# A change to a kernel

A Trainium2 kernel in raw Bass. Each change is traced through the code before it is run; then its result is given, and at the end why.

## The inputs

The reference program's inputs, by name, type and shape:

~~~text
x: float32 [128, 32, 256]
cond_2048: float32 [128, 256]
L0_cond_W_ih: float32 [256, 768]
L0_cond_W_hh: float32 [256, 768]
L0_cond_b_ih: float32 [768]
L0_cond_b_hh: float32 [768]
L0_ffn_w_gate_up: float32 [2048, 256]
L0_ffn_w_proj: float32 [256, 1024]
~~~

## The kernel

This version passes the check below. Parts that the changes do not touch are left out, as marked.

~~~python
from contextlib import ExitStack
import concourse.bass as bass
from concourse import mybir
ALU = mybir.AluOpType
ACT = mybir.ActivationFunctionType
F32 = mybir.dt.float32
F32R = mybir.dt.float32r
BF16 = mybir.dt.bfloat16
P = 128
KD = 2
GS = 4
QG = 64
EPS = 2.0 ** -23
# ... lines 14 to 20 stand in the diff
    B, T, D = x.shape
    H = w_proj.shape[1]
# ... lines 23 to 28 stand in the diff
            return ctx.enter_context(nc.sbuf_tensor(name, shape, dt))
        def psum(name, shape):
            return ctx.enter_context(nc.psum_tensor(name, shape, F32))
        def sem(name):
            return ctx.enter_context(nc.semaphore(name))
        ps_rz = psum("ps_rz", [P, 512])
        ps_n = psum("ps_n", [P, 512])
        ps_gate = psum("ps_gate", [P, 2, 512])
        ps_up = psum("ps_up", [P, 512])
        ps_out = psum("ps_out", [P, GS, D])
        ps_tr = psum("ps_tr", [P, KD, 2, P])
        x_all = sb("x_all", [P, T, D])
        x_in = sb("x_in", [P, 2, D])
        xT_hi = sb("xT_hi", [P, 2, KD, P], F32R)
        xT_lo = sb("xT_lo", [P, 2, KD, P], F32R)
        wi = sb("wi", [P, KD, G3])
        wh = sb("wh", [P, KD, G3])
        wi_hi = sb("wi_hi", [P, KD, G3], F32R)
# ... lines 47 to 53 stand in the diff
        ones = sb("ones", [P, 1])
        rz = sb("rz", [P, 2 * D])
        r_hn = sb("r_hn", [P, D])
        n_pre = sb("n_pre", [P, D])
        n_act = sb("n_act", [P, D])
        omz = sb("omz", [P, D])
        zh = sb("zh", [P, D])
        omz_n = sb("omz_n", [P, D])
        h_nat = sb("h_nat", [P, 2, D])
        new_hi = sb("new_hi", [P, KD, GS - 1, P], F32R)
        new_lo = sb("new_lo", [P, KD, GS - 1, P], F32R)
        grp_hi = sb("grp_hi", [P, KD, GS, P], F32R)
        grp_lo = sb("grp_lo", [P, KD, GS, P], F32R)
        wgu = sb("wgu", [P, 2 * HT, D])
        wpj = sb("wpj", [P, KD, H])
        wguT = sb("wguT", [P, KD, 2 * H], F32R)
        wpT = sb("wpT", [P, HT, D], F32R)
        q_abs = sb("q_abs", [P, 2, 512], BF16)
        q_sign = sb("q_sign", [P, 2, 512], BF16)
        q_ones = sb("q_ones", [P, P], BF16)
        sg = sb("sg", [P, 2, 512])
        gsg = sb("gsg", [P, 2, 512])
        hid = sb("hid", [P, 2, 512])
        hid_hi = sb("hid_hi", [P, RING, 512], F32R)
        hid_lo = sb("hid_lo", [P, RING, 512], F32R)
        hid_sq = sb("hid_sq", [P, 2, 512])
        sq_sum = sb("sq_sum", [P, 512])
        ms = sb("ms", [P, GS])
        inv = sb("inv", [P, GS])
        minus_half = sb("minus_half", [P, GS])
        o_st = sb("o_st", [P, GS, D])
# ... lines 85 to 91 stand in the diff
                                                  ("ld_x0", "ld_xr", "ld_c", "ld_wi", "ld_wh", "ld_b"))
# ... lines 93 to 103 stand in the diff
        r_hn_ok, n_pre_ok, zh_ok, omz_n_ok, h_ok, h_lo, x_lo = (
            sem(n) for n in ("r_hn_ok", "n_pre_ok", "zh_ok", "omz_n_ok", "h_ok", "h_lo", "x_lo"))
        grp_hi_ok, grp_lo_ok = sem("grp_hi_ok"), sem("grp_lo_ok")
        gate, up = sem("gate"), sem("up")
        sg_ok, hid_hi_ok, hid_sq_ok = sem("sg_ok"), sem("hid_hi_ok"), sem("hid_sq_ok")
        gsg_ok, hid_ok, hid_lo_ok = sem("gsg_ok"), sem("hid_ok"), sem("hid_lo_ok")
        sq_added = sem("sq_added")
        down, sq_tok, ms_ok, inv_ok, o_ok, stored = (
            sem(n) for n in ("down", "sq_tok", "ms_ok", "inv_ok", "o_ok", "stored"))
        def state(hi_lo, s):
            new, grp = (new_hi, grp_hi) if hi_lo == "hi" else (new_lo, grp_lo)
            return new[:, :, s, :] if s < GS - 1 else grp[:, :, s, :]
        units = [("gu", k, r) for r in (0, HT) for k in range(KD)]
        units += [("gu", k, r) for r in (4, HT + 4) for k in range(KD)]
        units += [("pj", 0, j) for j in range(0, HT, 2)]
        NU = len(units)
        unit_load = {0: 0, HT: 1, 4: 2, HT + 4: 3}
        def unit_dst(u):
            kind, k, r = units[u]
            if kind == "gu":
                return wguT[:, k, r * P:(r + 4) * P]
            return wpT[:, r:r + 2, :].rearrange("p j d -> p (j d)")
# ... lines 126 to 139 stand in the diff
                sp.wait_ge(o_ok, G + 1)
                sp.dma_start(out[:, bass.ts(G, GS), :], o_st[:]).then_inc(stored, 16)
            with sp.Fori(0, NG) as G:
                store(G)
            sp.wait_ge(stored, 16 * NG)
        @block.gpsimd
        def _(pool):
            nc.gpsimd.memset(ident[:], 0.0).then_inc(zeroed, 1)
            nc.gpsimd.memset(f32(pick[:]), 0.0).then_inc(zeroed, 1)
            nc.gpsimd.memset(f32(bias[:]), 0.0).then_inc(zeroed, 1)
            nc.gpsimd.memset(q_ones[:], 0.0).then_inc(zeroed, 1)
            pool.wait_ge(zeroed, 4)
            nc.gpsimd.affine_select(out=ident[:], in_=ident[:], compare_op=ALU.not_equal, fill=1.0,
                                    base=0, pattern=[[-1, P]], channel_multiplier=1).then_inc(consts, 1)
            nc.gpsimd.memset(ones[:], 1.0).then_inc(consts, 1)
            nc.gpsimd.memset(minus_half[:], -0.5).then_inc(consts, 1)
            parts = [f32(pick[row:row + 1, :]) for row in (0, 32)]
            parts += [q_ones[h * QG:(h + 1) * QG, h * QG:(h + 1) * QG] for h in range(P // QG)]
            for n, part in enumerate(parts):
                pool.wait_ge(consts, 3 + n)
# ... lines 160 to 187 stand in the diff
                                        ALU.add).then_inc(q_mag_ok, 1)
            def tile(G, j):
                n = 8 * G + j
                pool.wait_ge(hid_hi_ok, n + 1)
                nc.gpsimd.tensor_tensor(hid_lo[:, j % RING], hid[:, j % 2], f32(hid_hi[:, j % RING]),
                                        ALU.subtract).then_inc(hid_lo_ok, 1)
                if j:
                    pool.wait_ge(hid_sq_ok, n + 1)
                    if j > 1:
                        pool.wait_ge(sq_added, 7 * G + j - 1)
                    nc.gpsimd.tensor_tensor(sq_sum[:], sq_sum[:], hid_sq[:, j % 2],
                                            ALU.add).then_inc(sq_added, 1)
            def finish(G):
                pool.wait_ge(ms_ok, G + 1)
                nc.gpsimd.tensor_tensor(inv[:], ms[:], minus_half[:], ALU.pow).then_inc(inv_ok, 1)
            def iteration(g, carry):
                if carry:
                    tile(g - 2, 7)
                    finish(g - 2)
                for j in range(HT - 1):
                    tile(g - 1, j)
            iteration(1, False)
            with pool.Fori(2, NG) as g:
                iteration(g, True)
            iteration(NG, True)
            tile(NG - 1, 7)
            finish(NG - 1)
        @block.scalar
        def _(act):
            act.dma_start(h_nat[:, 1, :], cond).then_inc(ld_c, 16)
            act.dma_start(wh[:], w_hh.rearrange("(k p) n -> p k n", p=P)).then_inc(ld_wh, 16)
            def rz_gates(t):
                act.wait_ge(rz_sum, t + 1)
                nc.scalar.activation(rz[:], ps_rz[:], ACT.Sigmoid).then_inc(rz_ok, 1)
            def n_gate(t):
                act.wait_ge(n_pre_ok, t + 1)
                nc.scalar.activation(n_act[:], n_pre[:], ACT.Tanh).then_inc(n_ok, 1)
            def state_hi(t, s):
                act.wait_ge(hT, t + 2)
                nc.scalar.copy(state("hi", s), ps_tr[:, :, 0, :]).then_inc(h_hi, 1)
            def input_hi(t, b):
                act.wait_ge(xT, t + 1)
                nc.scalar.copy(xT_hi[:, b], ps_tr[:, :, 1, :]).then_inc(x_hi, 1)
            def stage(t, b):
                nc.scalar.copy(x_in[:, b, :], x_all[:, t, :]).then_inc(x_in_ok, 1)
            def silu_part(G, j):
                act.wait_ge(gate, 8 * G + j + 1)
                nc.scalar.activation(sg[:, j % 2], ps_gate[:, j % 2], ACT.Sigmoid).then_inc(sg_ok, 1)
            def hidden_parts(G, j):
                act.wait_ge(hid_ok, 8 * G + j + 1)
                nc.scalar.copy(hid_hi[:, j % RING], hid[:, j % 2]).then_inc(hid_hi_ok, 1)
                if j == 0:
                    if not (isinstance(G, int) and G == 0):
                        act.wait_ge(sq_tok, G)
                    nc.scalar.activation(sq_sum[:], hid[:, 0], ACT.Square).then_inc(hid_sq_ok, 1)
                    return
                if j >= 3:
                    act.wait_ge(sq_added, 7 * G + j - 2)
# ... lines 246 to 273 stand in the diff
                    t = GS * g + s
                    last = isinstance(g, int) and g == NG - 1
                    if ffn and s:
                        if s < 3:
                            hidden_parts(g - 1, 2 * s - 1)
                        else:
                            hidden_parts(g - 1, 5)
                    elif carry:
# ... lines 282 to 296 stand in the diff
                            silu_part(g - 1, 7)
                    if gru:
                        state_hi(t, s)
# ... lines 300 to 308 stand in the diff
                            silu_part(g - 1, 2 * s + 1)
                    if gru and not (last and s >= 1):
# ... lines 311 to 318 stand in the diff
                iteration(g, True, True, True)
            iteration(NG - 1, True, True, True)
            iteration(NG, False, True, True)
            hidden_parts(NG - 1, 7)
        @block.vector
        def _(dve):
            def candidate(t, s):
                dve.wait_ge(rz_ok, t + 1)
                dve.wait_ge(n_sum, t + 1)
                nc.vector.tensor_tensor(r_hn[:], rz[:, 0:D], ps_n[:, D:2 * D], ALU.mult).then_inc(r_hn_ok, 1)
                dve.wait_ge(r_hn_ok, t + 1)
                nc.vector.tensor_tensor(n_pre[:], r_hn[:], ps_n[:, 0:D], ALU.add).then_inc(n_pre_ok, 1)
                nc.vector.tensor_scalar(omz[:], rz[:, D:2 * D], -1.0, 1.0, ALU.mult, ALU.add)
                nc.vector.tensor_tensor(zh[:], rz[:, D:2 * D], h_nat[:, (s + 1) % 2, :],
                                        ALU.mult).then_inc(zh_ok, 1)
            def new_state(t, s):
                dve.wait_ge(n_ok, t + 1)
                dve.wait_ge(zh_ok, t + 1)
                nc.vector.tensor_tensor(omz_n[:], omz[:], n_act[:], ALU.mult).then_inc(omz_n_ok, 1)
                dve.wait_ge(omz_n_ok, t + 1)
                nc.vector.tensor_tensor(h_nat[:, s % 2, :], omz_n[:], zh[:], ALU.add).then_inc(h_ok, 1)
            def state_lo(t, s):
                dve.wait_ge(h_hi, t + 2)
                nc.vector.tensor_tensor(state("lo", s), ps_tr[:, :, 0, :], f32(state("hi", s)),
                                        ALU.subtract).then_inc(h_lo, 1)
            def input_lo(t, b):
                dve.wait_ge(x_hi, t + 1)
                nc.vector.tensor_tensor(xT_lo[:, b], ps_tr[:, :, 1, :], f32(xT_hi[:, b]),
                                        ALU.subtract).then_inc(x_lo, 1)
            def gated(G, j):
                dve.wait_ge(sg_ok, 8 * G + j + 1)
                nc.vector.tensor_tensor(gsg[:, j % 2], sg[:, j % 2], ps_gate[:, j % 2],
                                        ALU.mult).then_inc(gsg_ok, 1)
            def hidden(G, j):
                n = 8 * G + j
                dve.wait_ge(gsg_ok, n + 1)
                dve.wait_ge(up, n + 1)
                if not (isinstance(G, int) and n < 2):
                    dve.wait_ge(hid_sq_ok, n - 1)
                    dve.wait_ge(hid_lo_ok, n - 1)
                nc.vector.tensor_tensor(hid[:, j % 2], gsg[:, j % 2], ps_up[:], ALU.mult).then_inc(hid_ok, 1)
            def mean_square(G):
                dve.wait_ge(sq_tok, G + 1)
                nc.vector.tensor_scalar(ms[:], ps_gate[:, 1, 0:GS], 1.0 / H, EPS, ALU.mult,
                                        ALU.add).then_inc(ms_ok, 1)
            def rows_out(G):
                dve.wait_ge(down, G + 1)
                dve.wait_ge(inv_ok, G + 1)
                if not (isinstance(G, int) and G == 0):
                    dve.wait_ge(stored, 16 * G)
                for s in range(GS):
                    last = nc.vector.scalar_tensor_tensor(
                        out=o_st[:, s, :], in0=ps_out[:, s, :], scalar=inv[:, s:s + 1],
                        in1=x_all[:, GS * G + s, :], op0=ALU.mult, op1=ALU.add)
                last.then_inc(o_ok, 1)
# ... lines 374 to 401 stand in the diff
                    last = isinstance(g, int) and g == NG - 1
                    if ffn and s:
                        gated(g - 1, 2 * s - 1)
                        hidden(g - 1, 2 * s - 1)
                    if gru:
                        candidate(t, s)
                        if not (last and s >= 2):
# ... lines 409 to 417 stand in the diff
                            hidden(g - 1, 2 * s)
                        if s == 3:
                            gated(g - 1, 7)
                            hidden(g - 1, 7)
                    if carry and s == 0:
                        mean_square(g - 2)
                    if gru:
                        state_lo(t, s)
# ... lines 426 to 440 stand in the diff
            with dve.Fori(2, NG - 1) as g:
                iteration(g, True, True, True)
            iteration(NG - 1, True, True, True)
            iteration(NG, False, True, True)
            mean_square(NG - 1)
            rows_out(NG - 1)
        @block.tensor
        def _(pe):
            def add_bias(bank, c):
                pe.matmul(bank[:], pick[:], bias[:, c:c + 512], start=True, stop=False)
            def three_passes(dst, hi, lo, w_hi, w_lo, cols, stop):
                for k in range(KD):
                    pe.matmul(dst, hi[:, k, :], w_hi[:, k, cols], start=False, stop=False)
                    pe.matmul(dst, hi[:, k, :], w_lo[:, k, cols], start=False, stop=False)
                for k in range(KD):
                    mm = pe.matmul(dst, lo[:, k, :], w_hi[:, k, cols], start=False, stop=stop and k == KD - 1)
                return mm
            def input_rz(t, b):
                if not (isinstance(t, int) and t == 0):
                    pe.wait_ge(rz_ok, t)
                pe.wait_ge(x_lo, t + 1)
                add_bias(ps_rz, 0)
                three_passes(ps_rz[:], xT_hi[:, b], xT_lo[:, b], wi_hi, wi_lo, slice(0, 512), False)
            def input_n(t, b):
                if not (isinstance(t, int) and t == 0):
                    pe.wait_ge(n_pre_ok, t)
                add_bias(ps_n, 512)
                three_passes(ps_n[:, 0:D], xT_hi[:, b], xT_lo[:, b], wi_hi, wi_lo, slice(512, G3), False)
            def state_product(t, s):
                hi, lo = state("hi", (s - 1) % GS), state("lo", (s - 1) % GS)
                pe.wait_ge(h_hi, t + 1)
                cols = slice(0, 512)
                for k in range(KD):
                    pe.matmul(ps_rz[:], hi[:, k, :], wh_hi[:, k, cols], start=False, stop=False)
                    pe.matmul(ps_rz[:], hi[:, k, :], wh_lo[:, k, cols], start=False, stop=False)
                pe.wait_ge(h_lo, t + 1)
                for k in range(KD):
                    mm = pe.matmul(ps_rz[:], lo[:, k, :], wh_hi[:, k, cols], start=False, stop=(k == KD - 1))
                mm.then_inc(rz_sum, 1)
                three_passes(ps_n[:, D:2 * D], hi, lo, wh_hi, wh_lo, slice(512, G3), True).then_inc(n_sum, 1)
            def transpose_input(t, b, src):
                for k in range(KD):
                    mm = pe.transpose(ps_tr[:, k, 1, :], src[:, k * P:(k + 1) * P], ident[:])
                mm.then_inc(xT, 1)
            def transpose_state(t, s):
                pe.wait_ge(h_ok, t + 1)
                if not (isinstance(t, int) and t >= T - 2):
                    pe.wait_ge(x_lo, t + 3)
                for k in range(KD):
                    mm = pe.transpose(ps_tr[:, k, 0, :], h_nat[:, s % 2, k * P:(k + 1) * P], ident[:])
                mm.then_inc(hT, 1)
            def hidden_product(bank, G, j, row_tile, signal):
                for k in range(KD):
                    w = wguT[:, k, row_tile * P:(row_tile + 1) * P]
                    for i, part in enumerate((grp_hi, grp_lo)):
                        mm = pe.matmul(bank, w, part[:, k].rearrange("p s b -> p (s b)"),
                                       start=(k == 0 and i == 0), stop=(k == KD - 1 and i == 1))
                mm.then_inc(signal, 1)
            def gate_product(G, j):
                n = 8 * G + j
                if j == 0:
                    pe.wait_ge(grp_hi_ok, G + 1)
                    pe.wait_ge(grp_lo_ok, G + 1)
                if j == 1 and not (isinstance(G, int) and G == 0):
                    pe.wait_ge(ms_ok, G)
                if not (isinstance(G, int) and n < 2):
                    pe.wait_ge(gsg_ok, n - 1)
                hidden_product(ps_gate[:, j % 2], G, j, j, gate)
            def up_product(G, j):
                n = 8 * G + j
                if not (isinstance(G, int) and n < 1):
# ... lines 512 to 518 stand in the diff
                    for s in range(GS):
                        mm = pe.matmul(ps_out[:, s, :], part[:, j % RING, s * P:(s + 1) * P], wpT[:, j, :],
                                       start=(j == 0 and s % 2 == 0 and part is hid_hi),
                                       stop=(j == HT - 1 and part is hid_lo), skip_group_check=True)
                if j == HT - 1:
                    mm.then_inc(down, 1)
            def token_squares(G):
                pe.wait_ge(sq_added, 7 * (G + 1))
                pe.wait_ge(gsg_ok, 8 * (G + 1))
                for s in range(GS):
                    mm = pe.matmul(ps_gate[:, 1, s:s + 1], sq_sum[:, s * P:(s + 1) * P], ones[:],
                                   start=True, stop=True)
                mm.then_inc(sq_tok, 1)
            def q_transpose(u):
                kind, k, r = units[u]
                b = u % 2
                pe.wait_ge(ld_w[unit_load[r] if kind == "gu" else 4], 16)
                if u >= 2:
                    pe.wait_ge(q_sign_ok, u - 1)
                for i in range(4):
                    src = wgu[:, r + i, k * P:(k + 1) * P] if kind == "gu" else \
                        wpj[:, i % 2, (r + i // 2) * P:(r + i // 2 + 1) * P]
                    mm = pe.transpose(ps_gate[:, b, i * P:(i + 1) * P], src, ident[:])
                mm.then_inc(q_tr, 1)
            def q_group_sums(u):
                b = u % 2
                pe.wait_ge(q_abs_ok, u + 1)
                if u >= 2:
                    pe.wait_ge(q_mean_ok, u - 1)
                pe.matmul(ps_out[:, 2 * b:2 * b + 2, :].rearrange("p a d -> p (a d)"), q_ones[:], q_abs[:, b],
                          start=True, stop=True).then_inc(q_sum, 1)
            def ffn_item(g, item):
                kind, j = item[0], int(item[1:] or 0)
                if kind == "G":
                    gate_product(g - 1, j)
                elif kind == "U":
                    up_product(g - 1, j)
                elif kind == "D":
                    down_product(g - 1, j)
                elif kind == "C":
                    down_product(g - 2, j)
                else:
                    token_squares(g - 2)
            def iteration(g, gru, ffn, carry, prep=False):
                for s in range(GS):
                    t = GS * g + s
                    last = isinstance(g, int) and g == NG - 1
                    if gru:
                        state_product(t, s)
                        if not (last and s >= 2):
# ... lines 569 to 577 stand in the diff
                                input_rz(t + 1, (s + 1) % 2)
                        elif ffn and (carry or item[0] not in "CS"):
# ... lines 580 to 619 stand in the diff
def kernel(**inputs):
    import numpy as _np
    import concourse.bacc as _bacc
    from concourse import mybir as _mybir
    from concourse.bass_utils import run_bass_kernel_spmd as _run
    nc = _bacc.Bacc("TRN2", target_bir_lowering=False, num_devices=1)
    arrays, args = {}, []
    for name in _INS:
        a = _np.ascontiguousarray(inputs[name])
        arrays[f"in_{name}_dram"] = a
        args.append(nc.dram_tensor(f"in_{name}_dram", a.shape, _mybir.dt.from_np(a.dtype), kind="ExternalInput").ap())
    for i, (shape, dtype) in enumerate(_OUTS):
        dt = _mybir.dt.from_np(_np.dtype(dtype))
        args.append(nc.dram_tensor(f"out_{i}_dram", shape, dt, kind="ExternalOutput").ap())
# ... lines 634 to 637 left out
~~~

## The check

Each version is built for the chip and then run in the instruction-level simulator with its race detector on. The run must end, and the outputs must be finite and agree with the reference within bounds. A version can fail by a data race, a semaphore race, a deadlock, NaN or inf, wrong values, a read of memory that it has not written, or a refusal by the build. The simulator fills memory that was never written with NaN and refuses most reads of bytes that still belong to an earlier tile. The race detector takes semaphore waits and drains, with what follows from them, as order. Queue order serves between TensorE's matmuls and transposes, except in the row-tile case below; on another engine it does not order a compute instruction's write after an earlier compute instruction's read, whatever the distance. It also counts as data races, when nothing orders them, two engines on one PSUM bank and 32-partition quadrant, reads included; two matmuls from different row tiles of one tiling mode into one bank and quadrant; and two Pool instructions in which different Q7 cores both read or both write the same 16 partitions, the cores being counted from each operand's start partition. A wait on an engine's compute instruction covers its earlier compute instructions. Most reads of SBUF or PSUM bytes last written under another tensor's name are refused, padding included.

## Change 1, to the kernel above

~~~diff
--- before.py
+++ after.py
@@ -14,7 +14,9 @@
 RING = 4
 PE_BEFORE = [["C6", "G0", "in", "C7", "S"], ["G2", "U2", "in", "D0"],
              ["G4", "U4", "in", "D2"], ["G6", "U6", "in", "G7", "U7"]]
-PE_AFTER = [["U0", "G1", "U1"], ["G3", "U3", "D1"], ["G5", "U5", "D3"], ["D4", "D5"]]
+PE_AFTER = [["U0", "n", "G1", "U1"], ["n", "G3", "U3", "D1"], ["n", "G5", "U5", "D3"], ["n", "D4", "D5"]]
+PE_ALONE = ["G0", "C6", "U0", "C7", "S", "G1", "U1", "G2", "U2", "D0", "G3", "U3", "D1", "G4", "U4", "D2",
+            "G5", "U5", "D3", "G6", "U6", "D4", "G7", "U7", "D5", "C6", "C7", "S"]
 def f32(ap):
     return ap.bitcast(F32)
 def gru_ffn(nc, x, cond, w_ih, w_hh, b_ih, b_hh, w_gate_up, w_proj, out):
@@ -23,6 +25,7 @@
     HT = H // P
     NG = T // GS
     G3 = 3 * D
+    BR = 64
     assert B == P and D == KD * P and HT == 8 and w_gate_up.shape[0] == 2 * H and GS == 4
     with ExitStack() as ctx:
         def sb(name, shape, dt=F32):
@@ -47,7 +50,7 @@
         wi_lo = sb("wi_lo", [P, KD, G3], F32R)
         wh_hi = sb("wh_hi", [P, KD, G3], F32R)
         wh_lo = sb("wh_lo", [P, KD, G3], F32R)
-        b_raw = sb("b_raw", [P, 2, G3])
+        b_raw = sb("b_raw", [P, 2, 2 * D])
         bias = sb("bias", [P, 1024], F32R)
         pick = sb("pick", [P, P], F32R)
         ident = sb("ident", [P, P])
@@ -85,7 +88,7 @@
         b_row = sg[:].rearrange("p a c -> p (a c)")
         b_hi = gsg[:].rearrange("p a c -> p (a c)").bitcast(F32R)
         q_mean, q_scale = (hid[:, i, :].bitcast(BF16).rearrange("p (a c) -> p a c", a=2) for i in range(2))
-        q_keep, q_hat = (hid_sq[:, i, :].bitcast(BF16).rearrange("p (a c) -> p a c", a=2) for i in range(2))
+        q_keep, q_sk = (hid_sq[:, i, :].bitcast(BF16).rearrange("p (a c) -> p a c", a=2) for i in range(2))
         q_diff, q_mag = (o_st[:, 2 * i:2 * i + 2, :].rearrange("p a c -> p (a c)").bitcast(BF16)
                          .rearrange("p (a c) -> p a c", a=2) for i in range(2))
         ld_x0, ld_xr, ld_c, ld_wi, ld_wh, ld_b = (sem(n) for n in
@@ -93,11 +96,12 @@
         ld_w = [sem(f"ld_w{i}") for i in range(5)]
         zeroed, consts = sem("zeroed"), sem("consts")
         wi_hi_ok, wi_ok, wh_hi_ok, wh_ok = sem("wi_hi_ok"), sem("wi_ok"), sem("wh_hi_ok"), sem("wh_ok")
-        b_step, bias_ok = sem("b_step"), sem("bias_ok")
+        b_sum_ok, b_hi_ok, bias_hi_ok, bias_lo_ok = (sem(n) for n in
+                                                     ("b_sum_ok", "b_hi_ok", "bias_hi_ok", "bias_lo_ok"))
         q_tr, q_sum = sem("q_tr"), sem("q_sum")
         q_abs_ok, q_sign_ok, q_mean_ok = sem("q_abs_ok"), sem("q_sign_ok"), sem("q_mean_ok")
-        q_scale_ok, q_keep_ok, q_hat_ok, q_w_ok = (sem(n) for n in
-                                                   ("q_scale_ok", "q_keep_ok", "q_hat_ok", "q_w_ok"))
+        q_scale_ok, q_keep_ok, q_sk_ok, q_w_ok = (sem(n) for n in
+                                                  ("q_scale_ok", "q_keep_ok", "q_sk_ok", "q_w_ok"))
         q_diff_ok, q_mag_ok = sem("q_diff_ok"), sem("q_mag_ok")
         rz_sum, n_sum, hT, xT = sem("rz_sum"), sem("n_sum"), sem("hT"), sem("xT")
         x_in_ok, rz_ok, n_ok, h_hi, x_hi = (sem(n) for n in ("x_in_ok", "rz_ok", "n_ok", "h_hi", "x_hi"))
@@ -126,14 +130,19 @@
         block = ctx.enter_context(nc.Block())
         @block.sync
         def _(sp):
+            gu = w_gate_up.rearrange("(r p) d -> p r d", p=P)
+            def load_gate_up(i):
+                r = (0, HT, 4, HT + 4)[i]
+                sp.dma_start(wgu[:, r:r + 4, :], gu[:, r:r + 4, :]).then_inc(ld_w[i], 16)
+            load_gate_up(0)
             sp.dma_start(x_all[:, 0:GS, :], x[:, 0:GS, :]).then_inc(ld_x0, 16)
             sp.dma_start(wi[:], w_ih.rearrange("(k p) n -> p k n", p=P)).then_inc(ld_wi, 16)
-            for row in (0, 32):
-                for i, b in enumerate((b_ih, b_hh)):
-                    sp.dma_start(b_raw[row:row + 1, i, :], b.rearrange("(o n) -> o n", o=1)).then_inc(ld_b, 16)
-            gu = w_gate_up.rearrange("(r p) d -> p r d", p=P)
-            for i, r in enumerate((0, HT, 4, HT + 4)):
-                sp.dma_start(wgu[:, r:r + 4, :], gu[:, r:r + 4, :]).then_inc(ld_w[i], 16)
+            for i, b in enumerate((b_ih, b_hh)):
+                row = b.rearrange("(o n) -> o n", o=1).to_broadcast([BR, G3])
+                sp.dma_start(b_raw[0:BR, i, :], row[:, 0:2 * D]).then_inc(ld_b, 16)
+                sp.dma_start(b_row[0:BR, (2 + i) * D:(3 + i) * D], row[:, 2 * D:G3]).then_inc(ld_b, 16)
+            for i in range(1, 4):
+                load_gate_up(i)
             sp.dma_start(wpj[:], w_proj.rearrange("(k p) h -> p k h", p=P)).then_inc(ld_w[4], 16)
             sp.dma_start(x_all[:, GS:T, :], x[:, GS:T, :]).then_inc(ld_xr, 16)
             def store(G):
@@ -160,28 +169,19 @@
                 nc.gpsimd.memset(part, 1.0).then_inc(consts, 1)
             pool.wait_ge(ld_b, 64)
             pool.wait_ge(consts, 7)
-            for n, row in enumerate((0, 32)):
-                a = slice(row, row + 1)
-                if n:
-                    pool.wait_ge(b_step, 3)
-                nc.gpsimd.tensor_tensor(b_row[a, 0:512], b_raw[a, 0, 0:512], b_raw[a, 1, 0:512],
-                                        ALU.add).then_inc(b_step, 1)
-                nc.gpsimd.tensor_copy(b_row[a, 512:768], b_raw[a, 0, 512:768]).then_inc(b_step, 1)
-                nc.gpsimd.tensor_copy(b_row[a, 768:1024], b_raw[a, 1, 512:768]).then_inc(b_step, 1)
-            pool.wait_ge(b_step, 6)
-            nc.gpsimd.tensor_copy(b_hi[32:33, :], b_row[32:33, :]).then_inc(b_step, 1)
-            pool.wait_ge(b_step, 7)
-            nc.gpsimd.tensor_tensor(bias[32:33, :], b_row[32:33, :], f32(b_hi[32:33, :]),
-                                    ALU.subtract).then_inc(bias_ok, 1)
-            pool.wait_ge(bias_ok, 1)
-            nc.gpsimd.tensor_copy(bias[0:1, :], b_row[0:1, :]).then_inc(bias_ok, 1)
-            pool.wait_ge(bias_ok, 2)
+            nc.gpsimd.tensor_tensor(b_row[0:BR, 0:512], b_raw[0:BR, 0, :], b_raw[0:BR, 1, :],
+                                    ALU.add).then_inc(b_sum_ok, 1)
+            pool.wait_ge(b_sum_ok, 1)
+            pool.wait_ge(wi_hi_ok, 1)
+            nc.gpsimd.tensor_tensor(wi_lo[:, 1], wi[:, 1], f32(wi_hi[:, 1]), ALU.subtract).then_inc(wi_ok, 1)
+            pool.wait_ge(wh_hi_ok, 1)
+            nc.gpsimd.tensor_tensor(wh_lo[:, 1], wh[:, 1], f32(wh_hi[:, 1]), ALU.subtract).then_inc(wh_ok, 1)
             for u in range(NU):
                 b = u % 2
-                pool.wait_ge(q_hat_ok, u + 1)
+                pool.wait_ge(q_scale_ok, u + 1)
                 if u >= 2:
                     pool.wait_ge(q_w_ok, u - 1)
-                nc.gpsimd.tensor_tensor(q_diff[:, b], q_hat[:, b], q_abs[:, b],
+                nc.gpsimd.tensor_tensor(q_diff[:, b], q_scale[:, b], q_abs[:, b],
                                         ALU.subtract).then_inc(q_diff_ok, 1)
                 pool.wait_ge(q_diff_ok, u + 1)
                 nc.gpsimd.tensor_tensor(q_mag[:, b], q_abs[:, b], q_diff[:, b],
@@ -246,28 +246,47 @@
                 elif not (isinstance(G, int) and G == 0):
                     act.wait_ge(sq_added, 7 * G)
                 nc.scalar.activation(hid_sq[:, j % 2], hid[:, j % 2], ACT.Square).then_inc(hid_sq_ok, 1)
-            def q_parts(u):
+            def q_abs_of(u):
                 b = u % 2
                 act.wait_ge(q_tr, u + 1)
                 if u >= 2:
                     act.wait_ge(q_mag_ok, u - 1)
+                    act.wait_ge(q_keep_ok, u - 1)
                 nc.scalar.activation(q_abs[:, b], ps_gate[:, b], ACT.Abs).then_inc(q_abs_ok, 1)
+            def q_signs(u):
+                b = u % 2
                 if u >= 2:
-                    act.wait_ge(q_w_ok, u - 1)
+                    act.wait_ge(q_sk_ok, u - 1)
                 nc.scalar.activation(q_sign[:, b], ps_gate[:, b], ACT.Sign).then_inc(q_sign_ok, 1)
             def q_means(u):
                 b = u % 2
                 act.wait_ge(q_sum, u + 1)
+                if u >= 2:
+                    act.wait_ge(q_scale_ok, u - 1)
                 nc.scalar.activation(q_mean[:, b], ps_out[:, 2 * b:2 * b + 2, :], ACT.Copy,
                                      scale=1.0 / QG).then_inc(q_mean_ok, 1)
+            act.wait_ge(hT, 1)
+            nc.scalar.copy(state("hi", GS - 1), ps_tr[:, :, 0, :]).then_inc(h_hi, 1)
+            q_abs_of(0)
+            q_abs_of(1)
+            input_hi(0, 0)
+            q_signs(0)
+            q_signs(1)
             act.wait_ge(ld_wi, 16)
             nc.scalar.copy(wi_hi[:], wi[:]).then_inc(wi_hi_ok, 1)
-            act.wait_ge(hT, 1)
-            nc.scalar.copy(state("hi", GS - 1), ps_tr[:, :, 0, :]).then_inc(h_hi, 1)
-            input_hi(0, 0)
+            q_means(0)
+            q_means(1)
+            act.wait_ge(b_sum_ok, 1)
+            nc.scalar.copy(bias[0:32, :], b_row[0:32, :]).then_inc(bias_hi_ok, 1)
             act.wait_ge(ld_wh, 16)
             nc.scalar.copy(wh_hi[:], wh[:]).then_inc(wh_hi_ok, 1)
             input_hi(1, 1)
+            q_abs_of(2)
+            q_abs_of(3)
+            q_signs(2)
+            q_signs(3)
+            q_means(2)
+            q_means(3)
             stage(2, 0)
             def iteration(g, gru, ffn, carry, prep=False):
                 for s in range(GS):
@@ -282,15 +301,12 @@
                         hidden_parts(g - 2, 7)
                     if gru:
                         rz_gates(t)
-                        if prep:
-                            q_means_after(s)
                         n_gate(t)
                         if not (last and s >= 2):
                             input_hi(t + 2, s % 2)
                     if prep:
-                        q_parts(3 * s)
-                        q_parts(3 * s + 1)
-                        q_means(3 * s)
+                        q_abs_of(4 + 2 * s)
+                        q_abs_of(5 + 2 * s)
                     if ffn:
                         silu_part(g - 1, 2 * s)
                         if s == 3:
@@ -300,9 +316,10 @@
                         if s == 3:
                             nc.scalar.copy(grp_hi[:, :, 0:3, :], f32(new_hi[:])).then_inc(grp_hi_ok, 1)
                     if prep:
-                        q_parts(3 * s + 2)
-                        q_means(3 * s + 1)
-                        q_means(3 * s + 2)
+                        q_signs(4 + 2 * s)
+                        q_signs(5 + 2 * s)
+                        q_means(4 + 2 * s)
+                        q_means(5 + 2 * s)
                     if ffn:
                         hidden_parts(g - 1, 2 * s)
                         if s < 3:
@@ -311,8 +328,6 @@
                         if prep and s == 1:
                             act.wait_ge(ld_xr, 16)
                         stage(t + 3, (s + 1) % 2)
-            def q_means_after(s):
-                pass
             iteration(0, True, False, False, prep=True)
             iteration(1, True, True, False)
             with act.Fori(2, NG - 1) as g:
@@ -374,28 +389,40 @@
             def quantise(u):
                 b = u % 2
                 dve.wait_ge(q_mean_ok, u + 1)
+                if u >= 2:
+                    dve.wait_ge(q_diff_ok, u - 1)
                 nc.vector.tensor_scalar(q_scale[:, b], q_mean[:, b], 1e-8, None, ALU.max).then_inc(q_scale_ok, 1)
                 dve.wait_ge(q_scale_ok, u + 1)
                 nc.vector.scalar_tensor_tensor(out=q_keep[:, b], in0=q_scale[:, b], scalar=257.0 / 512.0,
                                                in1=q_abs[:, b], op0=ALU.mult, op1=ALU.is_lt).then_inc(q_keep_ok, 1)
                 dve.wait_ge(q_keep_ok, u + 1)
-                if u >= 2:
-                    dve.wait_ge(q_diff_ok, u - 1)
-                nc.vector.tensor_tensor(q_hat[:, b], q_keep[:, b], q_scale[:, b], ALU.mult).then_inc(q_hat_ok, 1)
+                dve.wait_ge(q_sign_ok, u + 1)
+                nc.vector.tensor_tensor(q_sk[:, b], q_keep[:, b], q_sign[:, b], ALU.mult).then_inc(q_sk_ok, 1)
             def signed(u):
                 b = u % 2
                 dve.wait_ge(q_mag_ok, u + 1)
-                dve.wait_ge(q_sign_ok, u + 1)
-                nc.vector.tensor_tensor(unit_dst(u), q_mag[:, b], q_sign[:, b], ALU.mult).then_inc(q_w_ok, 1)
-            dve.wait_ge(wi_hi_ok, 1)
-            nc.vector.tensor_tensor(wi_lo[:], wi[:], f32(wi_hi[:]), ALU.subtract).then_inc(wi_ok, 1)
+                dve.wait_ge(q_sk_ok, u + 1)
+                nc.vector.tensor_tensor(unit_dst(u), q_mag[:, b], q_sk[:, b], ALU.mult).then_inc(q_w_ok, 1)
             dve.wait_ge(h_hi, 1)
             nc.vector.tensor_tensor(state("lo", GS - 1), ps_tr[:, :, 0, :], f32(state("hi", GS - 1)),
                                     ALU.subtract).then_inc(h_lo, 1)
             input_lo(0, 0)
+            dve.wait_ge(b_sum_ok, 1)
+            nc.vector.tensor_copy(b_hi[32:BR, :], b_row[32:BR, :]).then_inc(b_hi_ok, 1)
+            dve.wait_ge(b_hi_ok, 1)
+            nc.vector.tensor_tensor(bias[32:BR, :], b_row[32:BR, :], f32(b_hi[32:BR, :]),
+                                    ALU.subtract).then_inc(bias_lo_ok, 1)
+            dve.wait_ge(wi_hi_ok, 1)
+            nc.vector.tensor_tensor(wi_lo[:, 0], wi[:, 0], f32(wi_hi[:, 0]), ALU.subtract).then_inc(wi_ok, 1)
+            quantise(0)
+            quantise(1)
             dve.wait_ge(wh_hi_ok, 1)
-            nc.vector.tensor_tensor(wh_lo[:], wh[:], f32(wh_hi[:]), ALU.subtract).then_inc(wh_ok, 1)
+            nc.vector.tensor_tensor(wh_lo[:, 0], wh[:, 0], f32(wh_hi[:, 0]), ALU.subtract).then_inc(wh_ok, 1)
             input_lo(1, 1)
+            signed(0)
+            signed(1)
+            quantise(2)
+            quantise(3)
             def iteration(g, gru, ffn, carry, prep=False):
                 for s in range(GS):
                     t = GS * g + s
@@ -409,9 +436,8 @@
                             input_lo(t + 2, s % 2)
                         new_state(t, s)
                     if prep:
-                        if s:
-                            signed(3 * s - 1)
-                        quantise(3 * s)
+                        signed(2 + 2 * s)
+                        signed(3 + 2 * s)
                     if ffn:
                         gated(g - 1, 2 * s)
                         if s:
@@ -426,15 +452,14 @@
                         if s == 3:
                             nc.vector.tensor_copy(grp_lo[:, :, 0:3, :], f32(new_lo[:])).then_inc(grp_lo_ok, 1)
                     if prep:
-                        signed(3 * s)
-                        quantise(3 * s + 1)
-                        quantise(3 * s + 2)
-                        signed(3 * s + 1)
+                        quantise(4 + 2 * s)
+                        quantise(5 + 2 * s)
                     if ffn and s == 0:
                         hidden(g - 1, 0)
                     if carry and s == 0:
                         rows_out(g - 2)
             iteration(0, True, False, False, prep=True)
+            signed(NU - 2)
             signed(NU - 1)
             dve.wait_ge(ld_xr, 16)
             iteration(1, True, True, False)
@@ -512,7 +537,9 @@
                     pe.wait_ge(hid_ok, n)
                 hidden_product(ps_up[:], G, j, HT + j, up)
             def down_product(G, j):
-                if j == 0 and not (isinstance(G, int) and G == 0):
+                if j == 0 and isinstance(G, int) and G == 0:
+                    pe.wait_ge(q_w_ok, NU)
+                elif j == 0:
                     pe.wait_ge(o_ok, G)
                 for part, ok in ((hid_hi, hid_hi_ok), (hid_lo, hid_lo_ok)):
                     pe.wait_ge(ok, 8 * G + j + 1)
@@ -569,9 +596,8 @@
                             pe.wait_ge(x_in_ok, t + 1)
                             transpose_input(t + 2, s % 2, x_in[:, s % 2, :])
                     if prep:
-                        q_transpose(3 * s)
-                        q_transpose(3 * s + 1)
-                        q_group_sums(3 * s)
+                        q_transpose(4 + 2 * s)
+                        q_transpose(5 + 2 * s)
                     for item in PE_BEFORE[s]:
                         if item == "in":
                             if gru and not (last and s == 3):
@@ -580,40 +606,52 @@
                             ffn_item(g, item)
                     if gru:
                         transpose_state(t, s)
-                        if not (last and s == 3):
-                            input_n(t + 1, (s + 1) % 2)
                     if prep:
-                        q_transpose(3 * s + 2)
-                        q_group_sums(3 * s + 1)
-                        q_group_sums(3 * s + 2)
-                    if ffn:
-                        for item in PE_AFTER[s]:
+                        q_group_sums(4 + 2 * s)
+                        q_group_sums(5 + 2 * s)
+                    for item in PE_AFTER[s]:
+                        if item == "n":
+                            if not (last and s == 3):
+                                input_n(t + 1, (s + 1) % 2)
+                        elif ffn:
                             ffn_item(g, item)
             pe.wait_ge(consts, 7)
             pe.wait_ge(ld_c, 16)
             for k in range(KD):
                 mm = pe.transpose(ps_tr[:, k, 0, :], h_nat[:, 1, k * P:(k + 1) * P], ident[:])
             mm.then_inc(hT, 1)
+            q_transpose(0)
+            q_transpose(1)
             pe.wait_ge(h_lo, 1)
             pe.wait_ge(ld_x0, 16)
             transpose_input(0, 0, x_all[:, 0, :])
+            q_group_sums(0)
+            q_group_sums(1)
             pe.wait_ge(x_lo, 1)
             transpose_input(1, 1, x_all[:, 1, :])
-            pe.wait_ge(x_lo, 2)
-            pe.wait_ge(wi_ok, 1)
-            pe.wait_ge(bias_ok, 2)
+            q_transpose(2)
+            q_transpose(3)
+            pe.wait_ge(bias_hi_ok, 1)
+            pe.wait_ge(bias_lo_ok, 1)
+            pe.wait_ge(wi_ok, 2)
             input_rz(0, 0)
             input_n(0, 0)
-            pe.wait_ge(wh_ok, 1)
+            q_group_sums(2)
+            q_group_sums(3)
+            pe.wait_ge(wh_ok, 2)
+            pe.wait_ge(x_lo, 2)
             iteration(0, True, False, False, prep=True)
-            pe.wait_ge(q_w_ok, NU)
+            pe.wait_ge(q_w_ok, 8)
+            pe.wait_ge(q_sign_ok, NU)
             iteration(1, True, True, False)
             with pe.Fori(2, NG - 1) as g:
                 iteration(g, True, True, True)
             iteration(NG - 1, True, True, True)
-            iteration(NG, False, True, True)
-            for item in ("C6", "C7", "S"):
-                ffn_item(NG + 1, item)
+            g = NG
+            for item in PE_ALONE:
+                ffn_item(g, item)
+                if item == "S":
+                    g = NG + 1
 _INS = ['x', 'cond_2048', 'L0_cond_W_ih', 'L0_cond_W_hh', 'L0_cond_b_ih', 'L0_cond_b_hh',
         'L0_ffn_w_gate_up', 'L0_ffn_w_proj']
 _OUTS = [((128, 32, 256), 'float32')]
~~~

### Trace

1. Hunks in order.
- PE_AFTER gains "n" (`input_n`); PE_ALONE is the new tail order.
- `BR = 64`; `b_raw` shrinks to [P, 2, 512].
- `q_hat` becomes `q_sk` (alias of `hid_sq[:, 1]`); new semaphores `b_sum_ok`, `b_hi_ok`, `bias_hi_ok`, `bias_lo_ok`, `q_sk_ok`.
- SP: broadcast bias loads into `b_raw` and `b_row` (alias of `sg`).
- Pool: one bias add, half of `wi_lo`/`wh_lo`, `q_diff` from `q_scale`.
- ACT: `q_parts` split into `q_abs_of`/`q_signs`; prologue handles units 0-3 and writes `bias[0:32]`.
- DVE: `quantise`/`signed` rewritten; writes `b_hi` (alias of `gsg`) and `bias[32:64]`.
- PE: prologue reordered; `q_w_ok` wait split into 8 and NU; tail loop.

2. Counts. NU = 4+4+4 = 12; units 0-7 write `wguT`, 8-11 write `wpT`. `ld_b`: 4 DMAs, 64, matching the wait. `wi_ok` and `wh_ok` get one increment each from Pool and DVE; PE waits for 2, the full count.

3. Bias bytes. Does the Pool add race the DMAs? `pool.wait_ge(ld_b, 64)` precedes it. `bias` memset: Pool's `zeroed` wait precedes `b_sum_ok`, which ACT and DVE await before writing. Partition ranges 0:32 and 32:64 are disjoint and start on quadrants; both DVE inputs start at 32. `pick` is 1 in rows 0 and 32 only, so the sum is hi(row 0) + lo(row 32); other rows are finite times 0. Later writes of `sg`/`gsg` follow PE's `bias_hi_ok`/`bias_lo_ok` waits through `gate`. Ordered.

4. Values. Old: mag = abs + (keep·scale − abs), times sign. New: mag = abs + (scale − abs), times keep·sign. For keep = 1 identical; for keep = 0 both give 0, since abs + (−abs) is exact.

5. ps_gate banks. `q_transpose(2)` waits `q_sign_ok >= 1`; `q_signs(0)` comes after `q_abs_of(0)` on ACT, so both reads of bank 0 are covered. `q_signs(u)` lost the `q_tr` wait, but `q_abs_of(u)` earlier on the queue holds it. First `gate_product` follows `pe.wait_ge(q_sign_ok, NU)`.

6. q_abs rewrite at u=2. Readers of slot 0: PE group sum 0, DVE keep 0, Pool diff/mag 0. `q_mag_ok >= 1` and `q_keep_ok >= 1` cover two; keep 0 follows `q_mean_ok >= 1`, which follows `q_sum >= 1`. `q_sign` rewrite waits `q_sk_ok, u - 1`, its only reader now. No gap.

7. q_mean, q_scale, q_keep. `q_means(2)` waits `q_scale_ok >= 1`. `q_scale` slot 0 rewrite in `quantise(2)`: Pool's read is covered by `q_diff_ok >= 1`. DVE's own keep-0 read: was it waited on? `dve.wait_ge(q_keep_ok, u + 1)` in `quantise(0)`. `q_keep` rewrite versus the `q_sk(0)` read: `signed(0)` waits `q_sk_ok >= 1` earlier. These three hold.

8. q_sk rewrite: is the read in `signed(u-2)` ordered before the write in `quantise(u)`? Both are on DVE. Prologue order: `signed(0)`, `signed(1)`, `quantise(2)`. `signed(0)` reads `q_sk[:, 0]` and increments `q_w_ok`; DVE never waits on `q_w_ok`. Waits in between:
- `signed(1)`: `q_mag_ok >= 2`, `q_sk_ok >= 2`; both come from instructions of unit 1 that precede `signed(0)`'s completion (Pool waits `q_w_ok` only from u=2).
- `quantise(2)`: `q_mean_ok >= 3` rests on ACT waits `q_mag_ok`, `q_keep_ok`, `q_sk_ok`, `q_scale_ok` up to 2, `x_hi` chain, `q_sum >= 3`; none follows `q_w_ok`. `q_diff_ok >= 1` is Pool unit 0.
- `dve.wait_ge(q_scale_ok, u + 1)` with u=2 waits on the DVE `tensor_scalar` of `quantise(2)`, issued after `signed(0)` and `signed(1)`. A wait on an engine's compute instruction covers its earlier compute instructions, so both reads are complete before `q_sk[:, 0]` is written.
Middle, s=1: `signed(4)`, `signed(5)`, then `quantise(6)` with `q_scale_ok >= 7`. Last, s=3: `signed(8)`, `signed(9)`, `quantise(10)`. The suspicion falls.

9. q_diff, q_mag on Pool. u=2 waits `q_w_ok >= 1`: covers `signed(0)`'s read of `q_mag`, and through `q_mag_ok >= 1` the earlier read of `q_diff`. Its `q_abs` read follows `q_scale_ok` ← `q_mean_ok` ← `q_sum` ← `q_abs_ok`.

10. ps_tr. Shape [P, 2, 2, 128] fp32 is 2 KiB: one bank, so all access must be serial. Chain: PE state transpose → `hT` → ACT copy → `h_hi` → DVE lo → `h_lo` → `transpose_input(0)` → `xT` → `input_hi(0)` → `x_hi` → `input_lo(0)` → `x_lo >= 1` → `transpose_input(1)` → ACT, DVE → `x_lo >= 2`, awaited before iteration 0. Serial throughout.

11. Prologue deadlock? ACT `q_abs_of(0/1)` need `q_tr` 1, 2, issued by PE before `h_lo`; `q_transpose(1)` needs only `ld_w[0]`. PE `q_transpose(3)` needs `q_sign_ok >= 2`, issued after `input_hi(0)`. PE awaits `wi_ok = 2`: DVE half needs `wi_hi_ok` (ACT, after `q_signs(1)`), Pool likewise. `bias_hi_ok` follows `q_means(1)`, whose `q_sum = 2` is earlier on PE. `q_abs_of(2)` needs `q_mag_ok >= 1`: Pool reaches it after `wh_hi_ok`, already issued. `q_group_sums(2/3)` then proceed. No cycle.

12. Iteration 0, s=0. PE `q_transpose(4/5)` need `q_sign_ok >= 3, 4` (prologue). ACT `q_abs_of(5)` needs `q_mag_ok >= 4`: Pool u=3 needs `q_scale_ok >= 4`, `q_w_ok >= 2`, both prologue. `q_signs(4)` needs `q_sk_ok >= 3`. `q_means(4)` needs `q_sum >= 5`, issued after `transpose_state`, needing only `h_ok` and `x_lo`. s=1: `q_abs_of(6)` needs `q_mag_ok >= 5`: `quantise(4)` and `signed(2)` are in s=0. The pattern repeats to unit 11.

13. Weakened `q_w_ok, 8`. `wguT` is complete at 8. `wpT` and ps_out: D0 of G=0 (iteration 1 is called with int g, G=0) waits `q_w_ok = 12`, which follows `q_mean_ok = 12`. Aliases: `hidden(0, 0)` and `hidden(0, 1)` write `hid` on DVE after `signed(11)`; the first one's `gsg_ok >= 1` wait is on a later DVE instruction, covering `q_mean` and `q_scale` reads, and Pool's through `q_mag_ok = 12`. ACT's first `hid_sq` write follows `hid_ok`, after `signed(11)`. `o_st` follows `down`.

14. Moved "n". At s=0 U0 precedes `input_n`; U0 waits `hid_ok >= 8G`, produced in the previous iteration's s=3. `input_n` keeps its `n_pre_ok` wait. Iteration NG no longer runs on PE, so the dropped `gru` guard is harmless.

15. PE_ALONE, g=8. G0(7) needs `gsg_ok >= 55`, `grp_*_ok >= 8`: iteration 7. C6(6) needs tile 54, Pool `tile(6,6)`. U0 needs `hid_ok >= 56`. C7 needs ACT `hidden_parts(6,7)`, Pool `tile(6,7)`, both first in their iteration. S writes bank 1 after `gsg_ok >= 56`. A doubt: `if item == "S": g = NG + 1` fires at the first "S", index 4, not the last.

16. Following it. After that S, g=9, and "G1" calls `gate_product(g - 1, 1)` with G=8, n=65. It waits `ms_ok >= 8` and `gsg_ok >= 64`. `ms_ok` stands at 7 after `mean_square(6)`; the eighth needs `sq_tok >= 8`, from `token_squares(7)`, the last PE_ALONE item, behind this wait. ACT stalls at `silu_part(7, 1)` on `gate >= 58`; `gate` stays at 57. PE never advances.

17. Weighing. No race or earlier fault emerged in steps 3-14; the float32r ACT write to `bias` resembles `wi_hi`'s but build acceptance of the broadcast DMA is not shown. The tail cycle of step 16 is certain on every schedule, so a deadlock at `pe.wait_ge(ms_ok, G)` is expected.

Verdict before the run: it deadlocks (chance of passing: 2 in 100).

### Result

The version deadlocked.

~~~text
DeadlockException: Deadlock detected!
simulate(): machine quiescent with 21 timeline(s) still parked — deadlock:
  core 0 I-1543: parked on SemWait { wait: SyncWait { sync_type: semaphore, id: 152, ant_name: Some("sg_ok"), wait_mode: sem_ge_imm, wait_value: Some(58), wait_reg: None }, receive_overhead_ns: 7 }
  core 0 I-2892: parked on SemWait { wait: SyncWait { sync_type: semaphore, id: 161, ant_name: Some("ms_ok"), wait_mode: sem_ge_imm, wait_value: Some(8), wait_reg: None }, receive_overhead_ns: 12 }
  core 0 I-294: parked on SemWait { wait: SyncWait { sync_type: semaphore, id: 153, ant_name: Some("hid_hi_ok"), wait_mode: sem_ge_imm, wait_value: Some(58), wait_reg: None }, receive_overhead_ns: 35 }
  core 0 I-3066: parked on SemWait { wait: SyncWait { sync_type: semaphore, id: 163, ant_name: Some("o_ok"), wait_mode: sem_ge_reg, wait_value: None, wait_reg: Some("SP_tmp_69") }, receive_overhead_ns: 0 }
  core 0 I-821: parked on SemWait { wait: SyncWait { sync_type: semaphore, id: 150, ant_name: Some("gate"), wait_mode: sem_ge_imm, wait_value: Some(58), wait_reg: None }, receive_overhead_ns: 8 }
[cut]
~~~

## Trying a fix

Steps 15 and 16 found it: PE is the `ms_ok` 8 waiter, and `gate` 58, `sg_ok` 58 and `hid_hi_ok` 58 wait behind it. The repair must keep `g` at `NG` through "D5", the unique last item of group `NG - 1` before the closing "C6".

~~~diff
--- before.py
+++ after.py
@@ -651,5 +651,5 @@
             for item in PE_ALONE:
                 ffn_item(g, item)
-                if item == "S":
+                if item == "D5":
                     g = NG + 1
 _INS = ['x', 'cond_2048', 'L0_cond_W_ih', 'L0_cond_W_hh', 'L0_cond_b_ih', 'L0_cond_b_hh',
~~~

With `g` at `NG` through "D5", G1 waits for `ms_ok` 7, which the first S supplies; the closing C6, C7 and S then use group `NG - 1`. Each item runs once, and D0 to D3 still precede U4 to U7, so the `RING` slots are freed in order. The risk is a race or wrong value that the deadlock hid, in the rewritten prologue or at left-out lines; steps 3 to 14 hold, so it weighs little. Chance of passing: 88 in 100.

The patched version passed the check.

The pass confirms that the early switch of `g` was the fault, and the check finds no second one behind the deadlock; the patched version was not run on a chip. The patch cures the fault, adds no wait or order, and gives up nothing of the change: `PE_ALONE` keeps its order.

## Why change 1 failed

A wait can be met only by an increment that does not itself sit behind that wait. `gate_product(G, 1)` waits for the mean square of the previous group, so `G` has to name the group being computed. Before the change, `iteration(NG, False, True, True)` held `g` at `NG` for the whole tail, and `NG + 1` served only the separate loop over "C6", "C7" and "S" after it.

A chip would hang as well: the Trainium skill's page "Debugging Trainium Hangs" names unsatisfiable semaphore waits as a cause of hangs.

The trace in hindsight. Steps 15 and 16 decided the case, and their reading holds.

Step 4 holds in its result, but in "for keep = 0 both give 0, since abs + (−abs) is exact" the reason covers the old version only: the new `q_mag` is abs + (scale − abs) whatever keep is, and its zero comes from `q_sk` = keep·sign.

Step 8 says too much where it puts the instruction behind `q_mag_ok >= 2` before `signed(0)`'s completion. Nothing orders Pool's work on unit 1 and `signed(0)` either way. The step needs only that this wait does not cover `signed(0)`, and its conclusion from `q_scale_ok` holds.

Step 17's doubt about the build accepting the broadcast DMA was settled by the first run, which reached the simulator. The patched version leaves the lines of steps 3 to 14 as they were, so its pass agrees with their finding of no race, deadlock or wrong value.

To carry over. When an explicit schedule list replaces a loop and an index is switched on an item's name, count how often that name occurs and recompute the group number and wait values of the item right after its first occurrence.
